# A change to a kernel

A Trainium2 kernel in raw Bass. Each change is traced through the code before it is run; then its result is given, and at the end why.

## The inputs

The reference program's inputs, by name, type and shape:

~~~text
L0_attn_x: float32 [8, 1024, 256]
L0_attn_W_dt: float32 [256, 256]
L0_attn_b_dt: float32 [256]
L0_attn_W_B: float32 [8, 256]
L0_attn_W_C: float32 [8, 256]
L0_attn_A_log: float32 [256, 8]
L0_attn_D_param: float32 [256]
L0_ffn_gate_w: float32 [15, 256]
L0_ffn_fc1_w: float32 [15, 512, 256]
L0_ffn_fc1_b: float32 [15, 512]
L0_ffn_geglu_mult: float32 [15, 256]
L0_ffn_fc2_w: float32 [15, 256, 256]
L0_ffn_fc2_b: float32 [15, 256]
L0_ffn_s_fc1_w: float32 [1024, 256]
L0_ffn_s_fc1_b: float32 [1024]
L0_ffn_s_geglu_mult: float32 [512]
L0_ffn_s_fc2_w: float32 [256, 512]
L0_ffn_s_fc2_b: float32 [256]
~~~

## The kernel

This version passes the check below. Parts that the changes do not touch are left out, as marked.

~~~python
from contextlib import ExitStack
import concourse.bass as bass
from concourse import mybir
F32 = mybir.dt.float32
I32 = mybir.dt.int32
U32 = mybir.dt.uint32
BF16 = mybir.dt.bfloat16
ALU = mybir.AluOpType
ACT = mybir.ActivationFunctionType
AX = mybir.AxisListType
ds = bass.ds
P = 128
EPS = 1e-5
DT_MID, DT_HALF = (0.1 + 0.001) / 2.0, (0.1 - 0.001) / 2.0
SHARP = 0.5
# ... lines 16 to 25 left out
def model_kernel(nc, x, W_dt_t, b_dt, W_bc_t, A_log, D_param, gate_t, fc1_t, fc1_b, mult_t, fc2_t,
                 fc2_b, s_fc1_t, s_fc1_b, s_mult, s_fc2_t, s_fc2_b, out):
    NB, T, D = x.shape
    N = A_log.shape[1]
# ... lines 30 to 32 left out
    TILES = TOK // P
# ... lines 34 to 55 left out
    with ExitStack() as ctx:
        def sb(name, shape, dt=F32):
            return ctx.enter_context(nc.sbuf_tensor(name, shape, dt))
        phase_sems = []
        phase_no = [0]
        def sem(name):
            phase_sems.append(nc.alloc_semaphore(f"{name}_of{phase_no[0]}"))
            return phase_sems[-1]
# ... lines 64 to 67 left out
        def wait(eng, signal, count):
            if not isinstance(count, int) or count > 0:
                eng.wait_ge(signal, count)
# ... lines 71 to 93 left out
        bank = ctx.enter_context(nc.psum_tensor("bank", [P, 8, 512], F32))
# ... lines 95 to 111 left out
        with ExitStack() as part:
            def sb(name, shape, dt=F32):
                return part.enter_context(nc.sbuf_tensor(name, shape, dt))
            a_neg = sb("a_neg", [P, KD, N])
            c_tok = sb("c_tok", [P, TILES, N])
# ... lines 117 to 120 left out
            def first_stage(order, held):
# ... lines 122 to 127 left out
                def sb(name, shape, dt=F32):
                    return weights_part.enter_context(nc.sbuf_tensor(f"{name}_in{held}", shape, dt))
# ... lines 130 to 135 left out
                def sb(name, shape, dt=F32):
                    return load_part.enter_context(nc.sbuf_tensor(f"{name}_in{held}", shape, dt))
# ... lines 138 to 148 left out
                parked = sems("parked")
# ... lines 150 to 161 left out
                with nc.Block() as block:
# ... lines 163 to 203 left out
                    def _(pool):
# ... lines 205 to 216 left out
                        def rstds(g, s):
# ... lines 218 to 220 left out
                            pool.tensor_scalar(rstd[s][:], meanvar[s][:, :, 1], EPS, None, ALU.add).then_inc(eps_added, 1)
# ... lines 222 to 229 left out
                        def add_skip(g, c):
                            pool.wait_ge(dx_made, g + 1)
                            pool.tensor_tensor(xin[c][:], xin[c][:], dx[c % 2][:], ALU.add).then_inc(skip_made, 1)
                        def add_log(j, s):
# ... lines 234 to 237 left out
                            pool.tensor_tensor(dt_j, dt_j, mag[s][:], ALU.add).then_inc(sp_made, 1)
# ... lines 239 to 253 left out
                    def _(dve):
# ... lines 255 to 272 left out
                        def positive(j, s):
# ... lines 274 to 277 left out
                            for e in range(KD):
                                last = dve.tensor_scalar(dts[:, e, kept_at(j)], bank[:, 2 * s + e, :], bdt[:, e:e + 1],
                                                         0.0, ALU.add, ALU.max)
                            last.then_inc(pos_made, 1)
                        def keep_c(j):
                            dve.wait_ge(c_turned, j + 1)
                            dve.tensor_copy(c_tok[:, ds(order[j] * GT, GT), :],
# ... lines 285 to 351 left out
                    def _(act):
                        act.wait_ge(c_loaded, 80)
                        act.activation(a_neg[:], a_neg[:], ACT.Tanh, scale=SHARP / (A_HALF + 1e-8)).then_inc(c_a, 1)
                        act.wait_ge(c_a, 1)
                        act.activation(a_neg[:], a_neg[:], ACT.Exp, scale=A_HALF / SHARP).then_inc(c_a, 1)
# ... lines 357 to 360 left out
                        def normalise(g, c):
# ... lines 362 to 366 left out
                            for i in range(GT):
                                last = act.activation(xn[s][:, i, :], xin[c][:, i, :], ACT.Identity, bias=off[s][:, i:i + 1],
                                                      scale=rstd[s][:, i:i + 1])
                            last.then_inc(xn_made, 1)
                        def copy_xT(g):
                            act.wait_ge(xn_turned, g + 1)
                            if g >= 2 * held:
                                act.wait_ge(parked[g % 2], 32 * ((g - 2 * held) // 2 + 1))
                            act.activation(xs[:, :, kept_at(g)], bank[:, 5:7, :], ACT.Copy).then_inc(xT_written, 1)
                        def logs(j, s):
                            act.wait_ge(projected, j + 1)
                            wait(act, c_turned, j - 3)
                            wait(act, bc_sent[j % 4], 16 * (j // 4))
                            act.activation(bc[j % 4][:], bank[0:2 * N, 4, :], ACT.Copy).then_inc(bc_kept, 1)
                            act.wait_ge(pos_made, j + 1)
                            wait(act, sp_made, j - 1)
                            settle(act)
                            for e in range(KD):
                                last = act.activation(mag[s][:, e, :], bank[:, 2 * s + e, :], ACT.Abs, bias=bdt[:, e:e + 1])
                            last.then_inc(mag_made, 1)
                            act.wait_ge(mag_made, j + 1)
                            act.activation(mag[s][:], mag[s][:], ACT.Exp, scale=-1.0).then_inc(e_made, 1)
                            act.wait_ge(e_made, j + 1)
                            act.activation(mag[s][:], mag[s][:], ACT.Ln, bias=one_col[:, 0:1]).then_inc(l_made, 1)
                        normalise(0, 0)
                        def step(it, c, g):
                            if g + 1 < GROUPS:
                                normalise(g + 1, (g + 1) % 4)
                            copy_xT(g)
                            if g > 1:
                                logs(g - 2, c % 2)
                        for g in range(GROUPS):
                            step(g // 4, g % 4, g)
                        logs(GROUPS - 2, 0)
                        logs(GROUPS - 1, 1)
                load_part.close()
                end_phase()
                weights_part.close()
            first_stage(list(range(2 * KEEP, GROUPS)) + list(range(2 * KEEP)), KEEP)
            held = KEEP * T
            gT4 = arena_x[:, 0:KD * held].rearrange("p (k b t) -> p k b t", k=KD, b=KEEP)
            dtT4 = arena_dt[:, 0:KD * held].rearrange("p (k b t) -> p k b t", k=KD, b=KEEP)
            fast_part = ExitStack()
            def sb(name, shape, dt=F32):
                return fast_part.enter_context(nc.sbuf_tensor(name, shape, dt))
            TB = T // P
            TH = T // 2
            STATES = 3
            state = [sb(f"state{s}", [P, KD, T]) for s in range(STATES)]
            BUFS = 3
            b_all = [sb(f"b_all{s}", [P, T]) for s in range(BUFS)]
# ... lines 418 to 423 stand in the diff
            sbx = sb("sbx", [P, 2 * KS])
            stats = sb("stats2", [P, GT, 6])
            meanvar = [sb(f"meanvar2_{s}", [P, GT, 2]) for s in range(2)]
            rstd = [sb(f"rstd2_{s}", [P, GT]) for s in range(2)]
            minus_mean = sb("minus_mean2", [P, GT])
            off = [sb(f"off2_{s}", [P, GT]) for s in range(2)]
            free_x, free_dt = [KD * held], [KD * held]
            def in_arena(arena, free, words):
                at = free[0]
                free[0] += words
                assert free[0] <= KD * TOK
                return arena[:, at:at + words]
            tanh_z = in_arena(arena_x, free_x, KD * T).rearrange("p (k t) -> p k t", k=KD)
            xnT = [in_arena(arena_x, free_x, KD * GN).rearrange("p (k t) -> p k t", k=KD) for _ in range(2)]
            xn2 = [in_arena(arena_x, free_x, GT * D).rearrange("p (i d) -> p i d", i=GT) for _ in range(2)]
            y_acc.append(in_arena(arena_dt, free_dt, TB * D).rearrange("p (t d) -> p t d", t=TB))
            sw1 = in_arena(arena_dt, free_dt, KD * 2 * FS).rearrange("p (k f) -> p k f", k=KD)
            HIDS = 3
            hid = [in_arena(arena_dt, free_dt, 2 * GN).rearrange("p (h t) -> p h t", h=2) for _ in range(HIDS)]
            assert free_dt[0] <= LOGITS_AT
            def decay(k):
# ... lines 445 to 450 stand in the diff
            b_loaded = sems("b_loaded", BUFS)
# ... lines 452 to 457 stand in the diff
            batch_loaded = sems("batch_loaded", 2)
            s_loaded, pads_made = sem("s_loaded"), sem("pads_made")
            st_made, ag_made, ep_made, mean_turned, rs_made, off_made = [sem(n) for n in (
                "st_made", "ag_made", "ep_made", "mean_turned", "rs_made", "off_made")]
            xn2_made, xn2_turned, xnT_made, logits_done, logits_kept = [sem(n) for n in (
                "xn2_made", "xn2_turned", "xnT_made", "logits_done", "logits_kept")]
            gate_done, x_done, gate_kept, x_kept = [sem(n) for n in ("gate_done", "x_done", "gate_kept", "x_kept")]
            xn2_stored, hid_stored = sems("xn2_stored"), sems("hid_stored", HIDS)
            UNITS = NB * N
            EARLY_SLOTS = EARLY * KS
            MEASURED, ROOTED, NORMALISED, TURNED, COPIED, FIRST_SLOT = 10, 12, 11, 11, 12, 12
            def group_at(j, after):
                g = (j - after) // KS
                return [g] if (j - after) % KS == 0 and 0 <= g < EARLY else []
            def slot_at(j):
                q = j - FIRST_SLOT
                return [q] if 0 <= q < EARLY_SLOTS else []
            with nc.Block() as block:
                @block.scalar
                def _(act):
                    act.preload_act_table_set("exp_and_others")
                    def clamp_dt(b):
                        if b >= KEEP:
                            act.wait_ge(batch_loaded[b % 2], 32 * ((b - KEEP) // 2 + 1))
                        dt_b = dtT4[:, :, b % KEEP, :]
                        act.activation(dt_b, dt_b, ACT.Tanh, bias=tanh_bias[:, 0:1],
                                       scale=SHARP / (DT_HALF + 1e-8)).then_inc(dt_tanh, 1)
                    def make_dt(b):
                        act.wait_ge(dt_tanh, b + 1)
                        dt_b = dtT4[:, :, b % KEEP, :]
                        act.activation(dt_b, dt_b, ACT.Identity, bias=dt_mid[:, 0:1],
                                       scale=DT_HALF / SHARP).then_inc(dt_made, 1)
                    def tanhs(j):
                        b, n = j // N, j % N
                        if n == 0:
                            act.wait_ge(dt_made, b + 1)
                        wait(act, decay_made, 2 * j)
                        for k in range(KD):
                            last = act.activation(tanh_z[:, k, :], dtT4[:, k, b % KEEP, :], ACT.Tanh, scale=a_neg[:, k, n:n + 1])
                        last.then_inc(tanh_made, 1)
                    def exps(j, k):
# ... lines 499 to 504 stand in the diff
                        if n == 0:
                            wait(act, sq_summed, b - 1)
                            onto = sq[b % 2]
                        else:
                            before_last = (j - 2) // N * (N - 1) + (j - 2) % N
                            wait(act, sq_made, before_last)
                            onto = sq_one[j % 2]
                        act.activation(onto[:], state[j % STATES][:, :, 0:T:SEG], ACT.Square).then_inc(sq_taken, 1)
                    def keep_gate(q):
                        act.wait_ge(gate_done, q + 1)
                        wait(act, hid_stored[q % HIDS], 16 * (q // HIDS))
                        act.activation(hid[q % HIDS][:, 0, :], bank[:, FC, :], ACT.Copy).then_inc(gate_kept, 1)
                    def keep_x(q):
                        i = q % KS
                        act.wait_ge(x_done, q + 1)
                        act.activation(hid[q % HIDS][:, 1, :], bank[:, FC, :], ACT.Identity, bias=sbx[:, i:i + 1])\
                           .then_inc(x_kept, 1)
                    def copy_xnT(g, k):
                        act.wait_ge(xn2_turned, KD * g + k + 1)
                        if k == 0:
                            wait(act, x_done, KS * (g - 1))
                            wait(act, logits_done, g - 1)
                        act.activation(xnT[g % 2][:, k, :], bank[:, SHARED, :], ACT.Copy).then_inc(xnT_made, 1)
                    clamp_dt(0)
                    make_dt(0)
                    tanhs(0)
                    exps(0, 0)
                    exps(0, 1)
                    for j in range(UNITS):
                        b, n = j // N, j % N
                        for q in slot_at(j - 2):
                            keep_x(q)
                        if j + 1 < UNITS:
                            tanhs(j + 1)
                            exps(j + 1, 0)
                        for g in group_at(j, COPIED):
# ... lines 541 to 546 stand in the diff
                        for g in group_at(j, COPIED):
                            copy_xnT(g, 1)
                        if n == 3 and b + 1 < NB:
# ... lines 550 to 555 stand in the diff
                        keep_gate(q)
                        keep_x(q)
                @block.gpsimd
                def _(pool):
                    pool.memset(all_logits, -3.0e38).then_inc(pads_made, 1)
                    def times_dt(b, k):
                        pool.wait_ge(dt_made, b + 1)
                        g_b = gT4[:, k, b % KEEP, :]
                        pool.tensor_tensor(g_b, g_b, dtT4[:, k, b % KEEP, :], ALU.mult).then_inc(g_made, 1)
                    def add_square(j):
                        b, n = j // N, j % N
                        pool.wait_ge(sq_taken, j + 1)
                        if n > 0:
                            wait(pool, sq_made, b * (N - 1) + n - 1)
                            pool.tensor_tensor(sq[b % 2][:], sq[b % 2][:], sq_one[j % 2][:], ALU.add).then_inc(sq_made, 1)
                    def rstds(g):
                        c = g % 2
                        pool.wait_ge(ag_made, g + 1)
                        wait(pool, xn2_made, g - 1)
                        pool.tensor_scalar(rstd[c][:], meanvar[c][:, :, 1], EPS, None, ALU.add).then_inc(ep_made, 1)
                        pool.wait_ge(ep_made, g + 1)
                        pool.tensor_scalar(minus_mean[:], meanvar[c][:, :, 0], -1.0, None, ALU.mult).then_inc(mean_turned, 1)
                        pool.tensor_tensor(rstd[c][:], rstd[c][:], minus_half[:].to_broadcast([P, GT]), ALU.pow)\
                            .then_inc(rs_made, 1)
                        pool.wait_ge(mean_turned, g + 1)
                        pool.wait_ge(rs_made, g + 1)
                        pool.tensor_tensor(off[c][:], minus_mean[:], rstd[c][:], ALU.mult).then_inc(off_made, 1)
                    def normalise(g):
                        pool.wait_ge(off_made, g + 1)
                        wait(pool, xn2_turned, KD * (g - 1))
                        wait(pool, xn2_stored[g % 2], 16 * (g // 2))
                        for i in range(GT):
# ... lines 588 to 593 stand in the diff
                        for hf in range(2):
                            here = slice(hf * TH, (hf + 1) * TH)
                            pool.wait_ge(b_loaded[j % BUFS], 16 * (j // BUFS + 1))
                            wait(pool, turned, BY_PE * (j - STATES) + (2 if hf == 0 else BY_PE))
                            wait(pool, sq_taken, j - STATES + 1)
                            if n == 0 and hf == 0:
                                pool.wait_ge(g_made, KD * (b + 1))
                            pool.tensor_tensor(
                                state[j % STATES][:, :, here], gT4[:, :, b % KEEP, here],
                                b_all[j % BUFS][:, here].unsqueeze(1).to_broadcast([P, KD, TH]), ALU.mult).then_inc(u_made, 1)
                        if j > 1:
# ... lines 605 to 620 stand in the diff
                                    bank[:, TURN + (BY_PE * j + q) % 2, i * D + k * P:i * D + (k + 1) * P],
                                    state[j % STATES][:, k, t // GT * CH + t % GT:(t // GT + 1) * CH:GT], ident[:])
                        last.then_inc(turned, 1)
                    def add_squares(b):
                        pe.wait_ge(sq_made, (N - 1) * (b + 1))
                        wait(pe, norms_checked, b)
                        wait(pe, xnT_made, KD * min(EARLY, 2 * b))
                        wait(pe, logits_kept, min(EARLY, 2 * b - 1))
                        for k in range(KD):
                            last = pe.matmul(norms_in_psum, ones[:], sq[b % 2][:, k, :], start=(k == 0), stop=(k == KD - 1))
                        last.then_inc(sq_summed, 1)
                    def fc1(q, h):
                        g, i = q // KS, q % KS
                        if h == 0:
                            pe.wait_ge(xnT_made, KD * (g + 1))
                            wait(pe, x_kept, q)
                        else:
                            pe.wait_ge(gate_kept, q + 1)
                        for k in range(KD):
                            last = pe.matmul(bank[:, FC, :], sw1[:, k, (FS, 0)[h] + i * P:(FS, 0)[h] + (i + 1) * P],
                                             xnT[g % 2][:, k, :], start=(k == 0), stop=(k == KD - 1))
                        last.then_inc((gate_done, x_done)[h], 1)
                    def logits(g):
                        wait(pe, norms_checked, (KS * g + FIRST_SLOT + 1) // N)
                        for i in range(GT):
                            for k in range(KD):
                                last = pe.matmul(bank[:, SHARED, i * (E + 1):i * (E + 1) + E], xnT[g % 2][:, k, i * P:(i + 1) * P],
                                                 sgate[:, k, :], start=(k == 0), stop=(k == KD - 1))
                        last.then_inc(logits_done, 1)
                    def turn_xn2(g, k):
                        pe.wait_ge(xn2_made, g + 1)
                        wait(pe, xnT_made, KD * g + k)
                        wait(pe, logits_kept, g)
                        wait(pe, norms_checked, (KS * g + TURNED) // N)
                        for i in range(GT):
                            last = pe.transpose(bank[:, SHARED, i * P:(i + 1) * P], xn2[g % 2][:, i, k * P:(k + 1) * P], ident[:])
                        last.then_inc(xn2_turned, 1)
                    pe.wait_ge(s_loaded, 48)
                    for j in range(UNITS):
                        turn(j, 0)
                        turn(j, 1)
                        if j > 0 and j % N == 0:
                            add_squares(j // N - 1)
                        for q in slot_at(j):
                            fc1(q, 0)
                        for g in group_at(j, TURNED):
                            turn_xn2(g, 0)
                        turn(j, 2)
                        turn(j, 3)
                        for g in group_at(j, TURNED):
                            turn_xn2(g, 1)
                        for q in slot_at(j):
                            fc1(q, 1)
                            if q % KS == 1:
                                logits(q // KS)
                    add_squares(NB - 1)
                @block.vector
                def _(dve):
                    dve.memset(in_bounds[:], 1.0).then_inc(bounds_clear, 1)
                    dve.wait_ge(bounds_clear, 1)
                    def check(b):
                        dve.wait_ge(sq_summed, b + 1)
                        dve.scalar_tensor_tensor(in_bounds[:], norms_in_psum, NORM2_SURE,
                                                 in_bounds[:], ALU.is_le, ALU.min).then_inc(norms_checked, 1)
                        dve.wait_ge(norms_checked, b + 1)
                    dve.wait_ge(dt_made, 1)
                    dve.tensor_tensor(gT4[:, 0, 0, :], gT4[:, 0, 0, :], dtT4[:, 0, 0, :], ALU.mult).then_inc(g_made, 1)
                    def scan(j, k):
                        dve.wait_ge(decay_made, 2 * j + k + 1)
                        dve.wait_ge(u_made, 2 * (j + 1))
                        h = state[j % STATES][:, k, :]
                        dve.tensor_tensor_scan(h, decay(k), h, 0.0, ALU.mult, ALU.add).then_inc(scanned, 1)
                    def add_y(j, q):
                        b, n = j // N, j % N
# ... lines 695 to 701 stand in the diff
                                c_tok[:, b * TB + t, n:n + 1], y_acc[b % ACCS][:, t, :], ALU.mult, ALU.add)
# ... lines 703 to 709 stand in the diff
                        wait(dve, off_made, g - 1)
                        for i in range(GT):
                            last = dve.bn_aggr(meanvar[g % 2][:, i, :], stats[:, i, :])
                        last.then_inc(ag_made, 1)
                    def keep_logits(g):
                        dve.wait_ge(logits_done, g + 1)
                        dve.wait_ge(pads_made, 1)
                        dve.tensor_copy(all_logits[:, g * GT:(g + 1) * GT, 0:E],
                                        bank[:, SHARED, 0:GT * (E + 1)].rearrange("p (i e) -> p i e", e=E + 1)[:, :, 0:E])\
                           .then_inc(logits_kept, 1)
                    for j in range(UNITS):
                        b, n = j // N, j % N
                        scan(j, 0)
                        if j > 0:
                            add_y(j - 1, 0)
                            add_y(j - 1, 1)
# ... lines 726 to 739 stand in the diff
                            keep_logits(g)
                    check(NB - 1)
                    dve.tensor_reduce(all_in[:], in_bounds[:], AX.X, ALU.min).then_inc(checked, 1)
                    dve.wait_ge(checked, 1)
                    dve.tensor_scalar(out_of_bounds[:], all_in[:], 0.5, None, ALU.is_lt).then_inc(checked, 1)
                    dve.wait_ge(checked, 2)
                @block.sync
                def _(sp):
                    def rows_of(t, b):
                        return t[b * T:(b + 1) * T, :].rearrange("(h p i) d -> p h i d", p=P, i=GT)
                    def halves(buf):
                        return buf[:].rearrange("p (h i) d -> p h i d", i=GT)
                    def load(b):
                        c = b % ACCS
                        wait(sp, acc_stored[c], 16 * (b // ACCS))
                        if b >= ACCS:
# ... lines 756 to 762 stand in the diff
                        wait(sp, u_made, 2 * (j - BUFS + 1))
                        sp.dma_start(b_all[j % BUFS][:], bc_rows[n, b * T:(b + 1) * T].partition_broadcast(P))\
                          .then_inc(b_loaded[j % BUFS], 16)
                    def load_batch(b):
                        c = b % KEEP
                        sp.wait_ge(scanned, 2 * N * (b - KEEP + 1))
                        wait(sp, batch_loaded[b % 2], 32 * ((b - KEEP) // 2))
                        sp.dma_start(gT4[:, :, c, :], x_parked[:, :, c * T:(c + 1) * T]).then_inc(batch_loaded[b % 2], 16)
                        sp.dma_start(dtT4[:, :, c, :], dt_parked[:, :, c * T:(c + 1) * T]).then_inc(batch_loaded[b % 2], 16)
                    def store_xn2(g):
                        sp.wait_ge(xn2_made, g + 1)
                        sp.dma_start(group_rows(x_norm, g), xn2[g % 2]).then_inc(xn2_stored[g % 2], 16)
                    def store_hid(q):
                        sp.wait_ge(gate_kept, q + 1)
                        sp.wait_ge(x_kept, q + 1)
                        sp.dma_start(hid_rows[q], hid[q % HIDS]).then_inc(hid_stored[q % HIDS], 16)
                    for j in range(BUFS):
                        load_b(j)
                    load(0)
                    load(1)
                    load(2)
                    sp.dma_start(sgate[:], gate_t.rearrange("(k p) e -> p k e", p=P)).then_inc(s_loaded, 16)
                    sp.dma_start(sw1, s_fc1_t.rearrange("(k p) f -> p k f", p=P)).then_inc(s_loaded, 16)
                    with nc.allow_non_contiguous_dma(reason="small constants, once"):
                        sp.dma_start(sbx[:], s_fc1_b.rearrange("(k p) -> p k", p=P)).then_inc(s_loaded, 16)
                    LATER = 5
                    for j in range(BUFS, UNITS + FIRST_SLOT + 2 + LATER + KS):
                        if j < UNITS:
                            load_b(j)
                        if j % N == 1 + LATER and N < j <= N * NB + 1 + LATER:
                            store(j // N - 1)
                        if j % N == LATER and j > N and j // N - 1 + KEEP < NB:
                            load_batch(j // N - 1 + KEEP)
                        if j >= 2 * N and (j - 2 * N) % N == LATER and j // N - 2 + ACCS < NB:
                            load(j // N - 2 + ACCS)
                        for g in group_at(j - LATER, NORMALISED + 1):
                            store_xn2(g)
                        for q in slot_at(j - LATER - 1):
                            store_hid(q)
                    for c in range(ACCS):
                        sp.wait_ge(acc_stored[c], 16 * len(range(c, NB, ACCS)))
                    for c in range(2):
                        sp.wait_ge(xn2_stored[c], 16 * len(range(c, EARLY, 2)))
                    for c in range(HIDS):
                        sp.wait_ge(hid_stored[c], 16 * len(range(c, EARLY_SLOTS, HIDS)))
            fast_part.close()
            end_phase()
            rescaled = nc.values_load(out_of_bounds[0:1, 0:1], min_val=0, max_val=1)
            with nc.If(rescaled > 0):
# ... lines 812 to 816 left out
                with nc.Block() as block:
                    @block.scalar
                    def _(act):
                        act.preload_act_table_set("exp_and_others")
                        for b in range(NB):
                            dt_b = dtT4[:, :, b, :]
                            act.activation(dt_b, dt_b, ACT.Tanh, bias=tanh_bias[:, 0:1],
                                           scale=SHARP / (DT_HALF + 1e-8)).then_inc(whole_tanh, 1)
                            act.wait_ge(whole_tanh, b + 1)
                            act.activation(dt_b, dt_b, ACT.Identity, bias=dt_mid[:, 0:1],
                                           scale=DT_HALF / SHARP).then_inc(whole_dt, 1)
# ... lines 828 to 835 left out
                def sb(name, shape, dt=F32):
                    return scan_part.enter_context(nc.sbuf_tensor(name, shape, dt))
# ... lines 838 to 848 left out
                scale = sb("scale", [P, NB])
# ... lines 850 to 867 left out
                with nc.Block() as block:
# ... lines 869 to 892 left out
                    def _(act):
                        act.preload_act_table_set("exp_and_others")
                        def body(it, s, seg, L):
# ... lines 896 to 899 left out
                            act.activation(z, z, ACT.Exp, scale=DA_HALF / SHARP).then_inc(dA_made[s], 1)
# ... lines 901 to 927 left out
                    def _(dve):
# ... lines 929 to 932 left out
                        def body(it, s, seg, L):
# ... lines 934 to 953 left out
                            dve.tensor_tensor(grid(h0), grid(t1), u3[:, :, :, 0], ALU.add).then_inc(h0_made, 1)
# ... lines 955 to 958 left out
                            dve.tensor_reduce(norm2[:], bank[:, 4, 0:W].rearrange("p (r b) -> p b r", r=R), AX.X,
                                              ALU.add).then_inc(norm2_made, 1)
                            dve.wait_ge(norm_made, seg + 1)
                            dve.tensor_scalar(norm[:], norm[:], 1e-8, None, ALU.add).then_inc(eps_in, 1)
                            dve.wait_ge(eps_in, seg + 1)
                            dve.reciprocal(scale[:], norm[:]).then_inc(inv_made, 1)
                            dve.wait_ge(inv_made, seg + 1)
                            dve.tensor_scalar(scale[:], scale[:], NORM_MAX, 1.0, ALU.mult, ALU.min).then_inc(scale_made, 1)
                            dve.wait_ge(scale_made, seg + 1)
                            dve.tensor_tensor(u3[:, :, :, 0], grid(h0), scale[:].unsqueeze(1).to_broadcast([P, R, NB]),
# ... lines 969 to 971 left out
                            dve.tensor_tensor_scan(h[:, 0:W * L], dA[s][:, 0:W * L], u[:, 0:W * L], 0.0, ALU.mult,
                                                   ALU.add).then_inc(scanned[s], 1)
# ... lines 974 to 984 left out
                            for k in range(KD):
                                last = dve.tensor_reduce(gT[:, k, :, at], cc[:, k].rearrange("p n b t -> p b t n"), AX.X,
                                                         ALU.add)
# ... lines 988 to 993 left out
                def sb(name, shape, dt=F32):
                    return turn_part.enter_context(nc.sbuf_tensor(name, shape, dt))
# ... lines 996 to 1000 left out
                with nc.Block() as block:
# ... lines 1002 to 1011 left out
                    def _(act):
                        def body(i):
                            wait(act, y_turned, i)
                            act.activation(ycp[:], xT[:, :, ds(i * P, P)], ACT.Copy).then_inc(y_copied, 1)
# ... lines 1016 to 1026 left out
                    def _(dve):
                        def body(i):
# ... lines 1029 to 1031 left out
                            dve.tensor_tensor(x2[:], xs[:], bank[:, 0, 0:D], ALU.add).then_inc(x2_made, 1)
# ... lines 1033 to 1036 left out
                def sb(name, shape, dt=F32):
                    return early_part.enter_context(nc.sbuf_tensor(name, shape, dt))
# ... lines 1039 to 1050 left out
                with nc.Block() as block:
# ... lines 1052 to 1069 left out
                    def _(pool):
                        pool.memset(all_logits, -3.0e38).then_inc(pads_made, 1)
                        for g in range(EARLY):
                            pool.wait_ge(ag_made, g + 1)
                            wait(pool, xn2_made, g)
                            pool.tensor_scalar(rstd[:], meanvar[:, :, 1], EPS, None, ALU.add).then_inc(ep_made, 1)
# ... lines 1076 to 1082 left out
                    def _(dve):
                        dve.wait_ge(s_loaded, 48)
                        for g in range(EARLY):
# ... lines 1086 to 1098 left out
                            for q in range(KS * g, KS * g + KS):
# ... lines 1100 to 1102 left out
                                dve.tensor_scalar(hid[:, 1, :], bank[:, 1, :], sbx[:, i:i + 1], None, ALU.add).then_inc(x_kept, 1)
                    @block.scalar
                    def _(act):
                        for g in range(EARLY):
# ... lines 1107 to 1109 left out
                            for i in range(GT):
                                last = act.activation(xn2[:, i, :], x2[:, i, :], ACT.Identity, bias=off[:, i:i + 1],
                                                      scale=rstd[:, i:i + 1])
# ... lines 1113 to 1116 left out
                            act.activation(xnT[:], bank[:, 4:6, :], ACT.Copy).then_inc(xnT_made, 1)
                            for q in range(KS * g, KS * g + KS):
                                act.wait_ge(gate_done, q + 1)
                                wait(act, hid_stored, 16 * q)
                                act.activation(hid[:, 0, :], bank[:, 0, :], ACT.Copy).then_inc(gate_kept, 1)
# ... lines 1122 to 1152 left out
        with ExitStack() as part:
            def sb(name, shape, dt=F32):
                return part.enter_context(nc.sbuf_tensor(name, shape, dt))
# ... lines 1156 to 1163 left out
            def sb(name, shape, dt=F32):
                return route_part.enter_context(nc.sbuf_tensor(name, shape, dt))
# ... lines 1166 to 1295 left out
            with nc.Block() as block:
# ... lines 1297 to 1354 left out
                def _(pool):
                    def rstds(n):
                        pool.wait_ge(ag_made, n + 1)
                        wait(pool, xn2_made, n)
                        pool.tensor_scalar(rstd[:], meanvar[:, :, 1], EPS, None, ALU.add).then_inc(ep_made, 1)
# ... lines 1360 to 1500 left out
                def _(act):
# ... lines 1502 to 1504 left out
                    def normalise(n):
# ... lines 1506 to 1508 left out
                        for i in range(GT):
                            last = act.activation(xn2[:, i, :], x2[n % 2][:, i, :], ACT.Identity,
                                                  bias=off[:, i:i + 1], scale=rstd[:, i:i + 1])
                        last.then_inc(xn2_made, 1)
                    def copy_xnT(n):
# ... lines 1514 to 1516 left out
                        act.activation(xnT[:], bank[:, 4:6, :], ACT.Copy).then_inc(xnT_made, 1)
                    def keep_fc1(e):
# ... lines 1519 to 1521 left out
                        act.activation(late_hid[e % 2][:, 0, :], bank[:, 0, :], ACT.Copy).then_inc(gate_kept, 1)
# ... lines 1523 to 1525 left out
                    def rows_into(j, p):
# ... lines 1527 to 1530 left out
                        act.activation(bank[:, (6, 2)[p], :].rearrange("p (i d) -> p i d", i=2),
                                       xm[j % 2][:, 2 * p:2 * p + 2, :], ACT.Copy).then_inc(rows_in, 1)
                    def one_hot(g, h):
# ... lines 1534 to 1537 left out
                        for m in range(HK):
                            last = act.activation(slot_hot[h][:, m, :], number[:, 0:P], ACT.Abs, scale=-1.0,
# ... lines 1540 to 1542 left out
                        for m in range(HK):
                            at = h * HK + m
                            last = act.activation(slot_hot[h][:, m, :], slot_hot[h][:, m, :], ACT.Relu,
                                                  scale=minus_no[g % 4][:, at:at + 1], bias=choice_no[g % 4][:, at:at + 1])
# ... lines 1547 to 1607 left out
                def _(dve):
# ... lines 1609 to 1632 left out
                    def choose(g):
# ... lines 1634 to 1641 left out
                        dve.scalar_tensor_tensor(choice_no[g % 4][:], best_f[s][:].rearrange("p i k -> p (i k)"), float(PER_EXPERT),
                                                 choice_all[:, ds(g * GK, GK)], ALU.mult, ALU.add).then_inc(no_made, 1)
# ... lines 1644 to 1651 left out
                        dve.tensor_reduce(taken[s], chosen[s].rearrange("p i k e -> p i e k"), AX.X, ALU.add)\
                           .then_inc(taken_made, 1)
                        dve.wait_ge(taken_made, g + 1)
                        for i in range(GT):
                            wait(dve, seen_made, GT * g + i)
                            onto = seen[s][:, i + 1, :] if i + 1 < GT else seen[1 - s][:, 0, :]
                            dve.tensor_tensor(onto, seen[s][:, i, :], taken[s][:, i, :], ALU.add).then_inc(seen_made, 1)
                    def rows(g):
# ... lines 1660 to 1668 left out
                        dve.tensor_reduce(picked[:], one_row, AX.X, ALU.add).then_inc(row_step, 1)
# ... lines 1670 to 1678 left out
                        dve.scalar_tensor_tensor(column[s][:], best_f[s][:].rearrange("p i k -> p (i k)"), float(RING_COLS),
                                                 slot_block[g % 4][:, 1, :], ALU.mult, ALU.add).then_inc(rows_made, 1)
# ... lines 1681 to 1698 left out
                    def add_out(j, p):
# ... lines 1700 to 1702 left out
                        dve.tensor_tensor(xm[j % 2][:, 2 * p:2 * p + 2, :], bank[:, (6, 2)[p], :].rearrange("p (i d) -> p i d", i=2),
                                          sb2[:].unsqueeze(1).to_broadcast([P, 2, D]), ALU.add).then_inc(acc_made, 1)
# ... lines 1705 to 1709 left out
                    def blocks():
                        table(dve.tensor_copy(blocks_i[:, FULL:FULL + GROUPS], counts_at[:, 0:GROUPS]))
                        table(dve.tensor_scalar(blocks_i[:, FROM:FROM + GROUPS + 1], counts_at, float(P - 1), None, ALU.add))
                        table(dve.tensor_scalar(blocks_i[:], blocks_i[:], 7, None, ALU.logical_shift_right))
                        dve.tensor_copy(blocks_at[:], blocks_i[:]).then_inc(blocks_made, 1)
                    def tiles_of_blocks():
# ... lines 1716 to 1719 left out
                        table(dve.tensor_scalar(ahead_f[:], full, -1.0, ring_no, ALU.mult, ALU.add))
# ... lines 1721 to 1726 left out
                        dve.tensor_tensor(to_newest[:], base, begun[:], ALU.add)
                        table(dve.tensor_copy(ahead_f[:], ahead_i[:]))
                        table(dve.scalar_tensor_tensor(to_newest[:], to_newest[:], -1.0, has_begun[:], ALU.add, ALU.mult))
                        dve.tensor_tensor(first_at[:], base, begun_at, ALU.subtract)
                        table(dve.tensor_tensor(block_no[:], ahead_f[:], full, ALU.add))
                        table(dve.tensor_tensor_scan(newest[:, 1:GROUPS + 1], none_begun[:], to_newest[:], 0.0, ALU.mult, ALU.add))
                        dve.tensor_tensor(begins[:], block_no[:], begun_at, ALU.is_ge)
                        table(dve.tensor_tensor(tile_of[:], first_at[:], block_no[:], ALU.add))
                        table(dve.tensor_tensor(tile_of[:], tile_of[:], newest[:, 0:GROUPS], ALU.subtract))
                        table(dve.tensor_tensor(tile_of[:], tile_of[:], begins[:], ALU.mult))
                        table(dve.tensor_tensor(tile_of[:], tile_of[:], newest[:, 0:GROUPS], ALU.add))
# ... lines 1738 to 1742 left out
                    def read_ids():
# ... lines 1744 to 1748 left out
                        table(dve.scalar_tensor_tensor(ids_f, ids[:], -1.0, empty, ALU.add, ALU.add))
# ... lines 1750 to 1793 left out
                    table(dve.tensor_reduce(z_sum[:], all_logits[:, :, 0:E], AX.X, ALU.add))
                    table(dve.reciprocal(z_sum[:], z_sum[:]))
                    table(dve.tensor_tensor(ek[:], ek[:], z_sum[:].unsqueeze(2).to_broadcast([P, TILES, TOPK]), ALU.mult))
                    table(dve.tensor_reduce(s_sum[:], ek[:], AX.X, ALU.add))
                    table(dve.tensor_scalar(s_sum[:], s_sum[:], 1e-20, None, ALU.add))
# ... lines 1799 to 1804 left out
            def sb(name, shape, dt=F32):
                return exp_part.enter_context(nc.sbuf_tensor(name, shape, dt))
# ... lines 1807 to 1832 left out
            with nc.Block() as block:
# ... lines 1834 to 1941 left out
                def _(act):
                    act.preload_act_table_set("gelu_and_others")
                    def xT_copy(c, j):
# ... lines 1945 to 1947 left out
                        act.activation(xgT[s][:], bank[:, s, 0:D].rearrange("p (k t) -> p k t", k=KD), ACT.Copy)\
# ... lines 1949 to 1957 left out
                    def step(it, c, j):
# ... lines 1959 to 1963 left out
                        act.activation(gluT[s][:], bank[:, 4 + s, 0:F].rearrange("p (k t) -> p k t", t=P), ACT.Copy)\
# ... lines 1965 to 1969 left out
                def _(dve):
# ... lines 1971 to 1976 left out
                    def add_bias(c, j):
# ... lines 1978 to 1981 left out
                        dve.tensor_tensor(hid[s][:], bank[:, 2 + s, :], b1[:, ds(e_no * (2 * F), 2 * F)],
                                          ALU.add).then_inc(hid_made, 1)
# ... lines 1984 to 1989 left out
                    def take_y(c, it, j):
# ... lines 1991 to 1993 left out
                        dve.tensor_tensor(ye[c % NB4][:], bank[:, 6 + c % 2, 0:D], b2[:, ds(e_no * D, D)], ALU.add)\
                           .then_inc(ye_made, 1)
                    def add_choice(m):
# ... lines 1997 to 2003 left out
                        onto = total_in[c][:, i, :]
                        dve.scalar_tensor_tensor(onto, y3_in[c][:, i, k * D:(k + 1) * D],
                                                 weight[:, n * HALF + i, k:k + 1], onto, ALU.mult, ALU.add).then_inc(added, 1)
# ... lines 2007 to 2059 left out
~~~

## The check

Each version is built for the chip and then run in the instruction-level simulator with its race detector on. The run must end, and the outputs must be finite and agree with the reference within bounds. A version can fail by a data race, a semaphore race, a deadlock, NaN or inf, wrong values, a read of memory that it has not written, or a refusal by the build. The simulator fills memory that was never written with NaN and refuses most reads of bytes that still belong to an earlier tile.

## Change 1, to the kernel above

~~~diff
--- before.py
+++ after.py
@@ -418,6 +418,7 @@
             sq = [sb(f"state_sq{s}", [P, KD, NORMS]) for s in range(2)]
             sq_one = [sb(f"sq_one{s}", [P, KD, NORMS]) for s in range(2)]
             ACCS = 3
+            scaled = [sb(f"scaled{s}", [P, 2 * D]) for s in range(2)]
             y_acc = [sb(f"y_acc{s}", [P, TB, D]) for s in range(2)]
             all_in = sb("all_in", [P, 1])
             sgate = sb("sgate", [P, KD, E])
@@ -445,6 +446,7 @@
                 return bank[:, 2 * k:2 * k + 2, :].rearrange("p b t -> p (b t)")
             TURN, FC, SHARED = 4, 6, 7
             STEPS = ((0, 1), (2, 3), (4, 5), (6, 7))
+            ON_DVE, ON_ACT = 3, 3
             BY_PE = len(STEPS)
             norms_in_psum = bank[:, SHARED, 64:64 + NORMS]
             tanh_made, decay_made, u_made = sem("z_tanh"), sem("decay_made"), sem("u_made")
@@ -452,6 +454,7 @@
             scanned, turned, y_added, sq_made, sq_summed = (
                 sem("scanned"), sem("turned"), sem("y_added"), sem("sq_made"), sem("sq_summed"))
             sq_taken = sem("sq_taken")
+            y_scaled, y_pooled = sem("y_scaled"), sem("y_pooled")
             norms_checked, bounds_clear, checked = sem("norms_checked"), sem("bounds_clear"), sem("checked")
             acc_loaded, acc_stored = sems("acc_loaded", ACCS), sems("acc_stored", ACCS)
             dt_tanh, dt_made, g_made = sem("dt_tanh"), sem("dt_made"), sem("g_made")
@@ -499,6 +502,15 @@
                         act.wait_ge(tanh_made, j + 1)
                         wait(act, scanned, 2 * (j - 1) + k + 1)
                         act.activation(decay(k), tanh_z[:, k, :], ACT.Exp, scale=DA_HALF / SHARP).then_inc(decay_made, 1)
+                    def scale_y(j):
+                        b, n = j // N, j % N
+                        act.wait_ge(turned, BY_PE * j + ON_ACT + 1)
+                        wait(act, y_pooled, j - 1)
+                        for i, t in enumerate(STEPS[ON_ACT]):
+                            last = act.activation(scaled[j % 2][:, i * D:(i + 1) * D],
+                                                  bank[:, TURN + (BY_PE * j + ON_ACT) % 2, i * D:(i + 1) * D], ACT.Copy,
+                                                  scale=c_tok[:, b * TB + t, n:n + 1])
+                        last.then_inc(y_scaled, 1)
                     def square(j):
                         b, n = j // N, j % N
                         act.wait_ge(scanned, 2 * (j + 1))
@@ -541,6 +553,8 @@
                             copy_xnT(g, 0)
                         for q in slot_at(j - 1):
                             keep_gate(q)
+                        if j > 0:
+                            scale_y(j - 1)
                         if j + 1 < UNITS:
                             exps(j + 1, 1)
                         square(j)
@@ -550,6 +564,7 @@
                             clamp_dt(b + 1)
                         if n == 4 and b + 1 < NB:
                             make_dt(b + 1)
+                    scale_y(UNITS - 1)
                     for q in slot_at(UNITS - 2):
                         keep_x(q)
                     for q in slot_at(UNITS - 1):
@@ -588,6 +603,15 @@
                             last = pool.tensor_scalar(xn2[g % 2][:, i, :], y_acc[g // 2 % ACCS][:, g % 2 * GT + i, :],
                                                       rstd[g % 2][:, i:i + 1], off[g % 2][:, i:i + 1], ALU.mult, ALU.add)
                         last.then_inc(xn2_made, 1)
+                    def add_scaled(j):
+                        b, n = j // N, j % N
+                        if n == 0:
+                            pool.wait_ge(acc_loaded[b % ACCS], 16 * (b // ACCS + 1))
+                        pool.wait_ge(y_scaled, j + 1)
+                        wait(pool, y_pooled, j)
+                        onto = y_acc[b % ACCS][:, 6:8, :]
+                        pool.tensor_tensor(onto, onto, scaled[j % 2][:].rearrange("p (t d) -> p t d", t=2), ALU.add)\
+                            .then_inc(y_pooled, 1)
                     times_dt(0, 1)
                     for j in range(UNITS):
                         b, n = j // N, j % N
@@ -605,16 +629,24 @@
                             add_square(j - 2)
                         if n in (6, 7) and b + 1 < NB:
                             times_dt(b + 1, n - 6)
+                        if j > 2:
+                            add_scaled(j - 3)
                         for g in group_at(j, ROOTED):
                             rstds(g)
                             normalise(g)
+                    add_scaled(UNITS - 3)
                     add_square(UNITS - 2)
+                    add_scaled(UNITS - 2)
                     add_square(UNITS - 1)
+                    add_scaled(UNITS - 1)
                 @block.tensor
                 def _(pe):
                     def turn(j, q):
                         pe.wait_ge(scanned, 2 * (j + 1))
-                        wait(pe, y_added, BY_PE * j + q - 1)
+                        if q == 1:
+                            wait(pe, y_scaled, j)
+                        else:
+                            wait(pe, y_added, ON_DVE * j + q - (1 if q > 1 else 0))
                         for i, t in enumerate(STEPS[q]):
                             for k in range(KD):
                                 last = pe.transpose(
@@ -695,7 +727,7 @@
                         if n == 0 and q == 0:
                             dve.wait_ge(acc_loaded[b % ACCS], 16 * (b // ACCS + 1))
                         dve.wait_ge(turned, BY_PE * j + q + 1)
-                        wait(dve, y_added, BY_PE * (j - 1) + q + 1)
+                        wait(dve, y_added, ON_DVE * (j - 1) + q + 1)
                         for i, t in enumerate(STEPS[q]):
                             last = dve.scalar_tensor_tensor(
                                 y_acc[b % ACCS][:, t, :], bank[:, TURN + (BY_PE * j + q) % 2, i * D:(i + 1) * D],
@@ -703,7 +735,8 @@
                         last.then_inc(y_added, 1)
                     def measure(g):
                         b = g // 2
-                        dve.wait_ge(y_added, BY_PE * N * (b + 1))
+                        dve.wait_ge(y_added, ON_DVE * N * (b + 1))
+                        dve.wait_ge(y_pooled, N * (b + 1))
                         for i in range(GT):
                             dve.bn_stats(stats[:, i, :], y_acc[b % ACCS][:, g % 2 * GT + i, :]).then_inc(st_made, 1)
                         dve.wait_ge(st_made, GT * (g + 1))
@@ -726,14 +759,13 @@
                         scan(j, 1)
                         if j > 0:
                             add_y(j - 1, 2)
-                            add_y(j - 1, 3)
                         if n == 1 and b > 0:
                             check(b - 1)
                         for g in group_at(j, MEASURED):
                             measure(g)
                         for g in group_at(j, FIRST_SLOT + 3):
                             keep_logits(g)
-                    for q in range(BY_PE):
+                    for q in range(ON_DVE):
                         add_y(UNITS - 1, q)
                     for g in range(EARLY):
                         if KS * g + FIRST_SLOT + 3 >= UNITS:
@@ -756,7 +788,8 @@
                             sp.wait_ge(xn2_made, 2 * (b - ACCS + 1))
                         sp.dma_start(halves(y_acc[c]), rows_of(x_skip, b)).then_inc(acc_loaded[c], 16)
                     def store(b):
-                        sp.wait_ge(y_added, (b + 1) * (N * BY_PE))
+                        sp.wait_ge(y_added, (b + 1) * (N * ON_DVE))
+                        sp.wait_ge(y_pooled, N * (b + 1))
                         sp.dma_start(rows_of(x_mid, b), halves(y_acc[b % ACCS])).then_inc(acc_stored[b % ACCS], 16)
                     def load_b(j):
                         b, n = j // N, j % N
~~~

### Trace

1. The hunks, in order.
 - Buffers: `scaled[0..1]`, each `[P, 2*D]` fp32.
 - Constants `ON_DVE, ON_ACT = 3, 3`; semaphores `y_scaled`, `y_pooled`.
 - ACT: `scale_y(j)` reads bank 5 and `c_tok`, and writes `scaled[j % 2]`. It is called as `scale_y(j - 1)` in the loop after `keep_gate`, and as `scale_y(UNITS - 1)` before the closing `keep_x`/`keep_gate` lines.
 - Pool: `add_scaled(j)` updates `y_acc[b % ACCS][:, 6:8, :]`. It runs three units late, with three calls in the tail.
 - PE: `turn` waits on `y_scaled` for q = 1, otherwise on recounted `y_added`.
 - DVE: `add_y` covers q = 0..2, `measure` waits on both counters, and the tail is `range(ON_DVE)`.
 - SP: `store` waits on both counters.

2. Does bank reuse hold? `TURN + (BY_PE * j + q) % 2` gives banks 4, 5, 4, 5 for q = 0..3. For j = 5:
 - q 0 needs bank 4 read by (4,2), the fifteenth `y_added`; the formula gives 3*5 = 15.
 - q 1 needs bank 5 read by ACT for unit 4; `y_scaled` 5.
 - q 2 needs (5,0), count 16; 15+2-1 = 16.
 - q 3 needs (5,1), count 17; 15+3-1 = 17.
 
 For j = 0, q 0 and q 1 have count 0 and the helper skips them. ACT reads bank 5 after `turned` reaches 4j+4, and PE next writes it after `y_scaled` j+1. DVE reads bank 5 only for q 1, before turn 3. No pair of engines meets in a bank.

3. Is `scaled` reused safely? `scale_y(5)` waits for `y_pooled` 4, so `add_scaled(3)`, the last reader of slot 1, is complete. `add_scaled(5)` waits for `y_scaled` 6. The two activations run on ACT's strict FIFO with the increment on the second. Both halves of `scaled` are written before the Pool read. Closed by `wait(act, y_pooled, j - 1)`.

4. Is the accumulator safe? DVE writes tiles 0..5 and Pool writes tiles 6..7. Pool's own read-after-write between units has `wait(pool, y_pooled, j)`, and the first unit of a batch waits for `acc_loaded`. `measure` waits for `y_pooled` N*(b+1) before its statistics, so `normalise` on Pool follows through `ag_made`. `store` waits for both counts. `load` of the same slot waits for `acc_stored` and `xn2_made`, so an `acc_loaded` wait cannot be met by a later load.

5. Operands. The ACT reads fp32 PSUM with a `[P, 1]` SBUF scale, which the Trainium skill's page "ScalarE: Activation LUTs" allows as a per-partition pointer. Whether the builder restricts `Copy` with a pointer scale is not printed. Pool's add touches SBUF only. With KD = 2 and P = 128, D is 256 and `scaled` takes 4 KiB per partition; the total cannot be formed.

6. Does the loop progress? `measure(0)` at DVE iteration 10 would have been satisfiable only with N at most 10, and the code uses n = 7, so N = 8 fits. Two groups per eight units then gives KS = 4. `measure(0)` needs `y_pooled` 8, from `add_scaled(7)` in Pool iteration 10. That needs `scale_y(7)` in ACT iteration 8, which is earlier. `measure(2)` at 18 needs `add_scaled(15)` in Pool iteration 18; before it Pool needs `sq_taken` 17, from ACT iteration 16. No cycle.

7. ACT iteration j blocks in `scale_y(j - 1)` until `turn(j - 1, 3)`. That needs `add_y(j - 1, 1)`, which DVE issues after `scan(j, 0)`. The decay for it comes from ACT iteration j-1 and u(j) from Pool iteration j, which waits only for `turned` of unit j-3 and `sq_taken` j-2. Closed.

8. PE has other work between turn 1 and turn 3, so each item is tested for a dependence on ACT behind `scale_y`.
 - `add_squares` at unit 8 needs `add_square(7)`, Pool iteration 9, fed by `square(7)`. Fine.
 - `turn_xn2(g, 0)` at J = 4g+11 needs Pool iteration J+1. Before that normalise stands `add_scaled(J - 2)`, fed by ACT iteration J-1. Fine.
 - `fc1(q, 0)` at J = q+12 has `wait(pe, x_kept, q)`, needing `keep_x(q - 1)`. That is `slot_at(j - 2)` in ACT iteration J+1, at the top, ahead of `scale_y(J)`. Fine inside the loop. For J = 20: q = 8, `keep_x(7)` leads ACT iteration 21, and `scale_y(20)` comes later there.
 - `keep_gate` for the same slot also precedes `scale_y`.

9. Does the tail keep that order? The loop ends at ACT iteration UNITS-1, which has done `keep_x` for slot_at(UNITS-3). After it comes `scale_y(UNITS - 1)`, waiting for `turned` 4*UNITS. Only then come `for q in slot_at(UNITS - 2): keep_x(q)` and `keep_gate`. On PE, iteration UNITS-1 runs turn 0, turn 1, then `for q in slot_at(j): fc1(q, 0)` with q = UNITS-13. Its wait `x_kept >= q` needs `keep_x(UNITS - 14)`, which is exactly slot_at(UNITS-2). So PE waits for a `keep_x` behind `scale_y(UNITS - 1)` in ACT's FIFO, while that ACT call waits for turn 3 behind `fc1` on PE. This is a cycle whenever slot UNITS-13 exists.

10. Does it exist? The condition is `UNITS - 13 < EARLY * KS`. EARLY's definition is left out. UNITS is 8*NB and the last slot sits at 12 + 4*EARLY - 1, so the largest EARLY that fits in the PE loop is 2*NB-3, putting the last slot exactly at UNITS-1. A smaller EARLY puts it at UNITS-5 or earlier and leaves the ACT tail idle. The kernel carries tail code for just those two slots, and `min(EARLY, 2 * b)` at b = NB-1 is a real limit for 2*NB-3. These fit a full schedule but do not prove it: the DVE `keep_logits` tail guard is idle at 2*NB-3 too.

11. The remaining tails. DVE's three `add_y(UNITS - 1, q)` match ON_DVE. Pool's `add_scaled(UNITS - 3)` to `add_scaled(UNITS - 1)` complete the count N*NB that the last `store` needs. If the slot is absent, `scale_y(UNITS - 1)` waits only for the turns and everything drains.

12. Weighing. Banks, slots, accumulator halves and recounted waits all close. The sole fault found is the ACT tail order, `scale_y(UNITS - 1)` ahead of `keep_x` of slot UNITS-2. It is certain on every schedule if the early work fills the loop, and harmless otherwise. The printed tail code makes the full case the likelier one, so the forecast is a deadlock between PE and ACT at the last unit, with a pass as the alternative.

Verdict before the run: it deadlocks (chance of passing: 37 in 100).

### Result

The version deadlocked.

~~~text
DeadlockException: Deadlock detected!
simulate(): machine quiescent with 13 timeline(s) still parked — deadlock:
  Core 0: PE waits for ACT, ACT waits for PE.
  The program has branches, so an instruction said to be still to come may never run.
  Core 0: PE is stuck at I-6388 (Matmult, kernel.py:672): x_kept_of1 (Sem146) is 50 and must be >= 51. ACT I-3021 (Activation, kernel.py:532) would add 1, but comes 3 instructions after I-3017, where ACT is stuck; 1 more instruction would add to it.
  Core 0: ACT is stuck at I-3017 (EventSemaphore, just before kernel.py:510): turned_of1 (Sem109) is 254 and must be >= 256. PE I-6395 (Matmult, kernel.py:652) would add 1, but comes 6 instructions after I-6388, where PE is stuck; 1 more instruction would add to it.
  Core 0: DVE is stuck at I-7785 (EventSemaphore, just before kernel.py:732): turned_of1 (Sem109) is 254 and must be >= 255. PE I-6395 (Matmult, kernel.py:652) would add 1, but comes 6 instructions after I-6388, where PE is stuck; 1 more instruction would add to it.
  Core 0: SP is stuck at I-8156 (DMACopy, kernel.py:811): x_kept_of1 (Sem146) is 50 and must be >= 51. ACT I-3021 (Activation, kernel.py:532) would add 1, but comes 3 instructions after I-3017, where ACT is stuck; 1 more instruction would add to it.
  Core 0: PL is stuck at I-4142 (EventSemaphore, just before kernel.py:613): y_scaled_of1 (Sem114) is 63 and must be >= 64. ACT I-3019 (Activation, kernel.py:510) would add 1, but comes 2 instructions after I-3017, where ACT is stuc
~~~

## Trying a fix

Step 9 found this fault. `UNITS` is 64: PE's `fc1(51, 0)` wants `x_kept` 51 from `keep_x(50)`, three instructions behind ACT's `scale_y(63)`, which wants `turned` 256. The repair puts `keep_x` of slot `UNITS - 2` first; the other printed tails keep their order.

~~~diff
--- before.py
+++ after.py
@@ -565,7 +565,7 @@
                         if n == 4 and b + 1 < NB:
                             make_dt(b + 1)
-                    scale_y(UNITS - 1)
                     for q in slot_at(UNITS - 2):
                         keep_x(q)
+                    scale_y(UNITS - 1)
                     for q in slot_at(UNITS - 1):
                         keep_gate(q)
~~~

`keep_x(50)` needs only `fc1(50, 1)` of PE unit 62, so `fc1(51, 0)` and turns 2 and 3 can follow. `keep_gate(51)` may stay behind `scale_y(63)`, because PE waits for `gate_kept` 52 only after turn 3. No count or buffer changes. Pool, DVE and the last `store` then drain. The remaining risk is a wrong value or a race that the stop hid, in the last unit or in left-out later phases. Chance of passing: 90 in 100.

The patched version passed the check.

The run confirms that, with `keep_x` of slot `UNITS - 2` ahead of `scale_y(UNITS - 1)`, all engines drain and the outputs agree in the simulator; the patched version was not run on a chip. The patch cures the fault. It keeps the whole split and adds no wait. The call could also stand after `keep_gate(51)` and before `keep_x(51)`, as in the loop.

## Why change 1 failed

The rule is that an engine must not block on a wait whose increments stand, on another engine, behind a wait that its own later instructions must meet. It comes from the code's waits and from the Trainium skill: ScalarE is strict FIFO and matmuls keep program order. Units inside the loop were protected because `keep_x` for `slot_at(j - 2)` leads `scale_y(j - 1)`. A chip would hang too (not run); the skill's page on debugging hangs names unsatisfiable semaphore waits as a cause.

The trace in hindsight. The forecast was right. Step 9 decided it, naming the exact pair of waits, and it holds, as does the order inside the loop in step 8.

Step 7 is false in "waits only for `turned` of unit j-3 and `sq_taken` j-2": the code also waits for `b_loaded`, and for `g_made` at n = 0. Step 11 is false in "waits only for the turns": `scale_y(63)` also has `wait(act, y_pooled, j - 1)`, which is 62. Neither affects the cycle, and the patched version passed with both waits in place.

Steps 6 and 10 inferred N = 8, KS = 4 and EARLY = 2*NB-3 from partial evidence; EARLY's definition is left out. The first result settles the open doubt of step 10: slot 51 = UNITS - 13 exists. It does not print N, KS or EARLY.

To carry over. When a software-pipelined loop gains a blocking call on one engine, check that the drain code after the loop keeps the loop's order between that call and the increments the other engine needs first, using the last unit's real counts.
